# Start-up order of the first graph's products and the last graph's closing residual, spread over PE, ACT, Pool and DVE

A Trainium2 kernel in raw Bass, reviewed for correctness before it was run.

## The reference

~~~python
import numpy as np
import jax
import jax.numpy as jnp
def _softmax(x, axis=-1):
    return jax.nn.softmax(x, axis=axis)
def _gelu(x):
    return jax.nn.gelu(x, approximate=True)
def _silu(x):
    return jax.nn.silu(x)
def _sigmoid(x):
    return jax.nn.sigmoid(x)
def _layernorm(x, axis=-1, eps=1e-05):
    m = jnp.mean(x, axis=axis, keepdims=True)
    v = jnp.var(x, axis=axis, keepdims=True)
    return (x - m) / jnp.sqrt(v + eps)
def _scatter_add(tgt, idx, src, axis=0):
    return tgt.at[idx].add(src)
def _segment_sum(src, seg, n):
    return jax.ops.segment_sum(src, seg, n)
kernel_name = 'mk_adj_resnorm_d2_adj_r2_12f4eb'
def setup_inputs(seed: int=0):
    np.random.seed(seed)
    _w = jnp.asarray
    def _rec_inputs():
        import jax
        import jax.numpy as jnp
        _gk = jax.random.key(seed)
        x = -0.0002928 + 1 * jax.random.normal(jax.random.fold_in(_gk, 1), (16, 512, 256), jnp.float32)
        _w = (1.0 + jnp.arange(512, dtype=jnp.float32)) ** (-0.5)
        _w = _w / _w.mean()
        _pij = jnp.clip(0.0078125 * _w[:, None] * _w[None, :], 0.0, 1.0)
        _a = jax.random.uniform(jax.random.fold_in(_gk, 2), (16, 512, 512)) < _pij
        _a = jnp.logical_or(_a, jnp.eye(512, dtype=bool))
        _af = _a.astype(jnp.float32)
        _af = _af * jax.random.uniform(jax.random.fold_in(_gk, 3), (16, 512, 512), jnp.float32, 0.05, 1)
        adj = _af
        return (x, adj)
    x, adj = _rec_inputs()
    def _L0_gnn_setup():
        import jax, jax.numpy as jnp
        import numpy as np
        N = 4096
        F = 256
        C = 256
        key = jax.random.key(seed)
        k1, k2, k3 = jax.random.split(key, 3)
        X = jax.random.normal(k1, (1, N, F), dtype=jnp.float32)
        A = jax.random.uniform(k2, (1, N, N), dtype=jnp.float32)
        kernel = jax.random.normal(k3, (F, C), dtype=jnp.float32) * (1.0 / np.sqrt(F))
        bias = jnp.zeros((C,), dtype=jnp.float32)
        return {'X': X, 'A': A, 'kernel': kernel, 'bias': bias}
    _L0_gnn_all = _L0_gnn_setup()
    _L0_gnn_in = {k: v for k, v in _L0_gnn_all.items() if k in ('kernel', 'bias')}
    del _L0_gnn_all
    def _L1_gnn_setup():
        import jax, jax.numpy as jnp
        import numpy as np
        B, N, DIN, DOUT, K = (4, 1024, 256, 256, 3)
        key = jax.random.key(seed)
        ks = jax.random.split(key, 8)
        X = jax.random.normal(ks[0], (B, N, DIN), dtype=jnp.float32)
        A = jax.random.uniform(ks[1], (B, N, N), dtype=jnp.float32)
        Wv = jax.random.normal(ks[2], (DIN, DOUT), dtype=jnp.float32) * 0.02
        bv = jax.random.normal(ks[3], (DOUT,), dtype=jnp.float32) * 0.02
        aw = jax.random.normal(ks[4], (2 * DOUT, 1), dtype=jnp.float32) * 0.05
        ab = jax.random.normal(ks[5], (1,), dtype=jnp.float32) * 0.05
        Wk = jax.random.normal(ks[6], (K, DIN, DOUT), dtype=jnp.float32) * 0.02
        bk = jax.random.normal(ks[7], (K, DOUT), dtype=jnp.float32) * 0.02
        return {'X': X, 'A': A, 'Wv': Wv, 'bv': bv, 'aw': aw, 'ab': ab, 'Wk': Wk, 'bk': bk}
    _L1_gnn_all = _L1_gnn_setup()
    _L1_gnn_in = {k: v for k, v in _L1_gnn_all.items() if k in ('Wv', 'bv', 'aw', 'ab', 'Wk', 'bk')}
    del _L1_gnn_all
    return {'x': x, 'adj': adj, 'L0_gnn_kernel': _L0_gnn_in['kernel'], 'L0_gnn_bias': _L0_gnn_in['bias'], 'L1_gnn_Wv': _L1_gnn_in['Wv'], 'L1_gnn_bv': _L1_gnn_in['bv'], 'L1_gnn_aw': _L1_gnn_in['aw'], 'L1_gnn_ab': _L1_gnn_in['ab'], 'L1_gnn_Wk': _L1_gnn_in['Wk'], 'L1_gnn_bk': _L1_gnn_in['bk']}
def reference(x, adj, L0_gnn_kernel, L0_gnn_bias, L1_gnn_Wv, L1_gnn_bv, L1_gnn_aw, L1_gnn_ab, L1_gnn_Wk, L1_gnn_bk):
    import jax
    import jax.numpy as jnp
    def _L0_gnn_ref(X, A, kernel, bias):
        import jax, jax.numpy as jnp
        import numpy as np
        N = 4096
        F = 256
        C = 256
        Ah = A + jnp.eye(A.shape[-1], dtype=A.dtype)[None, :, :]
        dh = jax.lax.rsqrt(jnp.sum(Ah, axis=-1))
        An = dh[:, :, None] * Ah * dh[:, None, :]
        out = jnp.einsum('bnm,bmf,fc->bnc', An, X, kernel) + bias
        return jax.nn.relu(out)
    def _L1_gnn_ref(X, A, Wv, bv, aw, ab, Wk, bk):
        import jax, jax.numpy as jnp
        import numpy as np
        B, N, DIN, DOUT, K = (4, 1024, 256, 256, 3)
        d = Wv.shape[1]
        Xw = X @ Wv + bv
        sj = Xw @ aw[:d, 0]
        si = Xw @ aw[d:, 0]
        e = jax.nn.leaky_relu(sj[:, None, :] + si[:, :, None] + ab[0], negative_slope=0.2)
        alpha_matrix = A * jnp.exp(e)
        transition = alpha_matrix / (jnp.sum(alpha_matrix, axis=-1, keepdims=True) + 1e-12)
        H = jnp.zeros(X.shape[:-1] + (d,), dtype=X.dtype)
        Xk = X
        for k in range(Wk.shape[0]):
            H = H + Xk @ Wk[k] + bk[k]
            Xk = jnp.einsum('bij,bjd->bid', transition, Xk)
        return jax.nn.relu(H)
    x = _layernorm(x + _L0_gnn_ref(x, adj, L0_gnn_kernel, L0_gnn_bias), axis=-1)
    x = _layernorm(x + _L1_gnn_ref(x, adj, L1_gnn_Wv, L1_gnn_bv, L1_gnn_aw, L1_gnn_ab, L1_gnn_Wk, L1_gnn_bk), axis=-1)
    return x
_drawn_inputs = setup_inputs
def setup_inputs(seed=0):
    import zlib
    import numpy as np
    out = dict(_drawn_inputs(seed))
    spreads = {'L0_gnn_bias': (0.0, 0.1)}
    factors = {'L1_gnn_Wv': 2.96, 'L1_gnn_bv': 8.0, 'L1_gnn_aw': 3.019}
    for name, (base, spread) in spreads.items():
        noise = np.random.default_rng([zlib.crc32(name.encode()), seed]).standard_normal(out[name].shape)
        drawn = base * np.exp(spread * noise) if base else spread * noise
        out[name] = jnp.asarray(drawn.astype(out[name].dtype))
    for name, factor in factors.items():
        out[name] = (out[name] * factor).astype(out[name].dtype)
    return out
~~~

## The kernel before

This version passed the check below.

Parts that the change does not touch are left out, as marked.

~~~python
from contextlib import ExitStack
import concourse.bass as bass
from concourse import mybir
F32 = mybir.dt.float32
F32R = mybir.dt.float32r
ALU = mybir.AluOpType
ACT = mybir.ActivationFunctionType
AX_X = mybir.AxisListType.X
P = 128
SLOPE = 0.2
NORM_EPS = 1e-5
SUM_EPS = 1e-12
def graph_layers(nc, x, adj, adj_t, kern, bias, wv, bv, aw, ab, wk, bk, out):
    G, N, F = x.shape
    NB = N // P
    FB = F // P
    FS = NB // FB
    NE = F + 2
    S_J, S_I = F, F + 1
    assert NB == 4 and FB == 2 and G % 2 == 0
    x_rows = x.rearrange("g (b p) f -> (g b) p f", p=P)
    adj_rows = adj.rearrange("g (b p) m -> (g b) p m", p=P)
# ... lines 23 to 26 left out
    with ExitStack() as ctx:
        def sb(name, shape, dt=F32):
            return ctx.enter_context(nc.sbuf_tensor(name, shape, dt))
        def sem(name):
            return ctx.enter_context(nc.semaphore(name))
        agg_ps = [ctx.enter_context(nc.psum_tensor(f"agg_ps{f}", [P, N], F32)) for f in range(FB)]
        ring = [ctx.enter_context(nc.psum_tensor(f"ring{i}", [P, 512], F32)) for i in range(NB)]
        turn_ps = [ctx.enter_context(nc.psum_tensor(f"turn_ps{f}", [P, N], F32)) for f in range(FB)]
# ... lines 35 to 105 left out
        agg_done = sem("agg_done")
        kern_done = sem("kern_done")
        turn_done = sem("turn_done")
        u2_done = sem("u2_done")
        uw1_done = sem("uw1_done")
        uw0_done = sem("uw0_done")
        target_done = sem("target_done")
        sv2_done = sem("sv2_done")
        sv1_done = sem("sv1_done")
        ah_hi_done = sem("ah_hi_done")
        xd_hi_done = sem("xd_hi_done")
        y_hi_done = sem("y_hi_done")
        x1t_hi_done = sem("x1t_hi_done")
        v2_hi_done = sem("v2_hi_done")
        u1_done = sem("u1_done")
        u0_done = sem("u0_done")
        x1_done = sem("x1_done")
        exp_done = sem("exp_done")
        s_hi_done = sem("s_hi_done")
        v1_hi_done = sem("v1_hi_done")
        out_done = sem("out_done")
        last_out_done = sem("last_out_done")
        last_s_done = sem("last_s_done")
        xd_lo_done = sem("xd_lo_done")
        y_lo_done = sem("y_lo_done")
        h0_done = sem("h0_done")
        r0_done = sem("r0_done")
        stat0_done = sem("stat0_done")
        agr0_done = sem("agr0_done")
        eps0_done = sem("eps0_done")
        shift0_done = sem("shift0_done")
        x1t_lo_done = sem("x1t_lo_done")
        score_done = sem("score_done")
        sj_done = sem("sj_done")
        v2_lo_done = sem("v2_lo_done")
        max_done = sem("max_done")
        s_lo_done = sem("s_lo_done")
        sum_done = sem("sum_done")
        inv_done = sem("inv_done")
        v1_done = sem("v1_done")
        v1_lo_done = sem("v1_lo_done")
        h1_done = sem("h1_done")
        r1_done = sem("r1_done")
        stat1_done = sem("stat1_done")
        agr1_done = sem("agr1_done")
        eps1_done = sem("eps1_done")
        shift1_done = sem("shift1_done")
        deg_done = sem("deg_done")
# ... lines 154 to 225 left out
        def _(pe):
            def three_passes(dst, terms, start=True, stop=True):
                for n, (l_hi, l_lo, r_hi, r_lo) in enumerate(terms):
                    pe.matmul(dst[:, 0:r_hi.shape[-1]], l_hi, r_hi, start=(start and n == 0), stop=False)
                    pe.matmul(dst[:, 0:r_lo.shape[-1]], l_hi, r_lo, start=False, stop=False)
                    last = pe.matmul(dst[:, 0:r_hi.shape[-1]], l_lo, r_hi, start=False,
                                     stop=(stop and n == len(terms) - 1))
                return last
            def aggregate(t, between=None, early=False):
                pe.wait_ge(ah_lo_done, t + 4)
                pe.wait_ge(xd_lo_done, t + 4)
                for f in range(FB):
                    if not early:
                        pe.wait_ge(u0_done, t - 8 + FS * (f + 1))
                    cols = slice(f * P, (f + 1) * P)
                    terms = [(xd_hi[:, j, cols], xd_lo[:, j, cols], ah_hi[:, j, :], ah_lo[:, j, :])
                             for j in range(NB)]
                    if f == 0:
                        three_passes(agg_ps[f], terms[:1], stop=False)
                        if between:
                            between()
                        last = three_passes(agg_ps[f], terms[1:], start=False)
                    else:
                        last = three_passes(agg_ps[f], terms)
                    last.then_inc(agg_done, FS)
            def times_kernel(t, first=False):
                pe.wait_ge(y_lo_done, t + 4)
                for i in range(NB):
                    if not first:
                        pe.wait_ge(u1_done, t - 4 + i + 1)
                    rows = slice(i * P, (i + 1) * P)
                    three_passes(ring[i], [(y_hi[:, f, rows], y_lo[:, f, rows], kern_hi[:, f, :], kern_lo[:, f, :])
                                           for f in range(FB)]).then_inc(kern_done, 1)
            def turn_x1(t, k, first=False):
                pe.wait_ge(x1_done, t + 4)
                for f in range(FB):
                    if not first:
                        pe.wait_ge(exp_done if f == 0 else x1t_lo_done, t)
                    for i in range(NB):
                        last = pe.transpose(turn_ps[f][:, i * P:(i + 1) * P], x1[k][:, i, f * P:(f + 1) * P],
                                            ident[:, :])
                    last.then_inc(turn_done, FS)
            def x1_rows(f, i):
                rows = slice(i * P, (i + 1) * P)
                return x1t_hi[:, f, rows], x1t_lo[:, f, rows]
            def times_w2(t, first=False):
                pe.wait_ge(x1t_lo_done, t + 4)
                for i in range(NB):
                    pe.wait_ge(h0_done if first else h1_done, (t + 4 if first else t) - 4 + i + 1)
                    three_passes(ring[i], [(*x1_rows(f, i), w2s_hi[:, f, :], w2s_lo[:, f, :]) for f in range(FB)])\
                        .then_inc(u2_done, 1)
            def times_w1(t):
                for i in range(NB):
                    pe.wait_ge(v2_lo_done, t + i + 1)
                    three_passes(ring[i], [(*x1_rows(f, i), w1_hi[:, f, :], w1_lo[:, f, :]) for f in range(FB)])\
                        .then_inc(uw1_done, 1)
            def times_w0(t, last=False):
                pe.wait_ge(y_lo_done, t + 4 if last else t + 8)
                for i in range(NB):
                    three_passes(spare_ps(i), [(*x1_rows(f, i), w0_hi[:, f, :], w0_lo[:, f, :]) for f in range(FB)])\
                        .then_inc(uw0_done, 1)
            def spread_targets(t):
                pe.wait_ge(score_done, t + 4)
                for i in range(NB):
                    last = pe.transpose(target_ps[:, i * P:(i + 1) * P],
                                        score[:, i, 1:2].to_broadcast([P, P]), ident[:, :])
                last.then_inc(target_done, 4)
            def times_s_v2(t):
                for i in range(NB):
                    pe.wait_ge(h0_done, t + 4 + i + 1)
                    rows = slice(i * P, (i + 1) * P)
                    for j in range(NB):
                        if i == 0:
                            pe.wait_ge(s_lo_done, t + j + 1)
                        done = three_passes(ring[i], [(s_hi[:, j, rows], s_lo[:, j, rows], v2_hi[:, j, :],
                                                       v2_lo[:, j, :])], start=(j == 0), stop=(j == NB - 1))
                    done.then_inc(sv2_done, 1)
            def times_s_v2_by_source(t):
                for j in range(NB):
                    pe.wait_ge(s_lo_done, t + j + 1)
                    for i in range(NB):
                        if j == 0:
                            pe.wait_ge(u1_done, t + i + 1)
                        rows = slice(i * P, (i + 1) * P)
                        done = three_passes(ring[i], [(s_hi[:, j, rows], s_lo[:, j, rows], v2_hi[:, j, :], v2_lo[:, j, :])],
                                            start=(j == 0), stop=(j == NB - 1))
                        if j == NB - 1:
                            done.then_inc(sv2_done, 1)
            def times_s_v1(t, i, sources=range(NB)):
                pe.wait_ge(v1_lo_done, t + sources[-1] + 1)
                pe.wait_ge(v1_done, t + i + 1)
                rows = slice(i * P, (i + 1) * P)
                done = three_passes(ring[i], [(s_hi[:, j, rows], s_lo[:, j, rows], v1_hi[:, j, :], v1_lo[:, j, :])
                                              for j in sources], start=0 in sources, stop=NB - 1 in sources)
                if NB - 1 in sources:
                    done.then_inc(sv1_done, 1)
            def graph(t, k, first=False, last=False):
                times_w2(t, first)
                if last:
                    spread_targets(t)
                else:
                    aggregate(t + 4, between=lambda: spread_targets(t), early=first)
                times_w1(t)
                if not last:
                    times_kernel(t + 4)
                if last:
                    times_w0(t, last)
                    times_s_v2_by_source(t)
                else:
                    times_s_v2(t)
                    times_w0(t)
                if last:
                    for j in range(2):
                        for i in range(NB):
                            times_s_v1(t, i, sources=[j])
                for i in range(NB):
                    times_s_v1(t, i, range(2 if last else 0, NB))
                    if i == 1 and not last:
                        turn_x1(t + 4, 1 - k)
            pe.wait_ge(const_ready, 4)
            aggregate(0, early=True)
            pe.wait_ge(kernel_ready, 1)
            times_kernel(0, first=True)
            turn_x1(0, 0, first=True)
            pe.wait_ge(weights_ready, 1)
            graph(0, 0, first=True)
            with pe.Fori(4, 4 * (G - 2) - 3, 8) as t0:
                for half in range(2):
                    graph(t0 + 4 * half, 1 - half)
            graph(4 * (G - 1), 1, last=True)
        @block.scalar
        def _(act):
            def high_adj(t, k, first=False):
                act.wait_ge(ld_at[k], loaded_at(k, t))
                if not first:
                    act.wait_ge(agg_done, t)
                act.activation(ah_hi[:, :, :], a_t[k][:, :, :], ACT.Copy).then_inc(ah_hi_done, 4)
            def row_sums(t, blocks=NB):
                act.wait_ge(ld_nat, t * 4 + 16)
                for i in range(blocks):
                    act.activation(a_nat[:, i, :], a_nat[:, i, :], ACT.Copy, accum_out=deg[:, i:i + 1])\
                       .then_inc(deg_done, 1)
            def high_xd(t, k, first=False):
                act.wait_ge(ld_x[k], loaded(k, t))
                act.wait_ge(dh_done, t + 4)
                if not first:
                    act.wait_ge(agg_done, t)
                for i in range(NB):
                    act.activation(xd_hi[:, i, :], xin[k][:, i, :], ACT.Copy, scale=dh[k][:, i:i + 1])\
                       .then_inc(xd_hi_done, 1)
            def high_y(t, f):
                act.wait_ge(agg_done, t + FS * (f + 1))
                act.activation(y_hi[:, f, :], agg_ps[f][:, :], ACT.Copy).then_inc(y_hi_done, FS)
            def high_x1t(t):
                for f in range(FB):
                    act.wait_ge(turn_done, t + FS * (f + 1))
                    act.activation(x1t_hi[:, f, :], turn_ps[f][:, :], ACT.Copy).then_inc(x1t_hi_done, FS)
            def high_v2(t):
                for i in range(NB):
                    act.wait_ge(score_done, t + i + 1)
                    act.activation(v2_hi[:, i, 0:F], ring[i][:, 0:F], ACT.Copy).then_inc(v2_hi_done, 1)
            def take_u1(t, i):
                act.wait_ge(uw1_done, t + i + 1)
                act.activation(u1[:, i, :], ring[i][:, 0:F], ACT.Copy).then_inc(u1_done, 1)
            def take_u0(t, i):
                act.wait_ge(uw0_done, t + 2 * (i // 2 + 1))
# ... lines 392 to 397 left out
            def exps(t, j):
# ... lines 399 to 402 left out
                act.activation(exp_b[:, j, :], target_ps[:, :], ACT.Exp, bias=sj_slope[:, j:j + 1], scale=SLOPE)\
                   .then_inc(exp_done, 1)
            def high_s(t, j, by_vector=False):
                if by_vector:
                    act.wait_ge(last_s_done, (j + 1) // 2)
# ... lines 408 to 413 left out
            def norm_out(t, k, first_block, n=2):
                act.wait_ge(shift1_done, t + (first_block + 2 if n == 1 else 4))
                if first_block == 0:
                    act.wait_ge(out_free, t * 4 + 16)
# ... lines 418 to 420 left out
            def graph(t, k, first=False, last=False, ahead=True):
# ... lines 422 to 424 left out
                if last:
                    take_u1(t, 0)
                    high_s(t, 0)
                    for i in range(1, NB):
                        take_u1(t, i)
                    high_s(t, 1, by_vector=True)
                    exps(t, NB - 1)
                    high_s(t, 2)
                    high_s(t, 3, by_vector=True)
                else:
                    high_y(t + 4, 0)
                    exps(t, NB - 1)
# ... lines 437 to 441 left out
                    high_s(t, 2)
                    take_u1(t, 2)
                    high_s(t, 3)
                    take_u1(t, 3)
                if ahead:
                    row_sums(t + 8)
                    high_adj(t + 8, k)
                    high_xd(t + 8, k)
                if last:
                    for i in range(NB):
                        take_u0(t, i)
                    norm_out(t - 4, 1 - k, 0)
                    norm_out(t - 4, 1 - k, 2)
                    for i in range(NB):
                        high_v1(t, i, 1)
                else:
                    high_v1(t, 0, 2)
                    high_v1(t, 2, 1)
                    high_v1(t, 3, 1)
                    norm_x1(t + 4, 1 - k, 0)
                    take_u0(t, 0)
                    norm_x1(t + 4, 1 - k, 1)
                    take_u0(t, 1)
                    norm_x1(t + 4, 1 - k, 2)
                    take_u0(t, 2)
                    norm_x1(t + 4, 1 - k, 3)
                    take_u0(t, 3)
                    if not first:
                        norm_out(t - 4, 1 - k, 0)
                    high_x1t(t + 4)
                    if not first:
                        norm_out(t - 4, 1 - k, 2)
            row_sums(0, blocks=2)
            high_xd(0, 0, first=True)
            for dst, src in ((aw_rep, aw.rearrange("n one -> (n one)")), (bv_rep, bv), (bias0[:, :], bias),
                             (bk_rep, bk), (ab_rep[:, :], ab)):
# ... lines 478 to 496 left out
        def _(dve):
            def low_xd(t, k, first_block):
                for i in range(first_block, first_block + 2):
                    dve.wait_ge(xd_hi_done, t + i + 1)
                    dve.scalar_tensor_tensor(xd_lo[:, i, :], xin[k][:, i, :], dh[k][:, i:i + 1],
                                             xd_hi[:, i, :].bitcast(F32), ALU.mult, ALU.subtract)\
                       .then_inc(xd_lo_done, 1)
            def low_y(t, f):
                dve.wait_ge(y_hi_done, t + FS * (f + 1))
                dve.tensor_tensor(y_lo[:, f, :], agg_ps[f][:, :], y_hi[:, f, :].bitcast(F32), ALU.subtract)\
                   .then_inc(y_lo_done, FS)
            def layer0_out(t, k, i):
                dve.wait_ge(kern_done, t + i + 1)
                dve.scalar_tensor_tensor(h0[:, i, :], ring[i][:, 0:F], dh[k][:, i:i + 1], bias0[:, :],
                                         ALU.mult, ALU.add).then_inc(h0_done, 1)
            def residual0(t, k, i):
                dve.wait_ge(h0_done, t + i + 1)
                dve.scalar_tensor_tensor(r0[:, i, :], h0[:, i, :], 0.0, xin[k][:, i, :],
                                         ALU.max, ALU.add).then_inc(r0_done, 1)
            def layer0_stats(t, i):
                dve.wait_ge(r0_done, t + i + 1)
                dve.bn_stats(stats[0][:, i, :], r0[:, i, :]).then_inc(stat0_done, 1)
            def moments(t, layer, stat_done, agr_done, i0=0, n=NB):
                dve.wait_ge(stat_done, t + i0 + n)
                dve.memset(pace[:, :], 0.0)
                for i in range(i0, i0 + n):
                    dve.bn_aggr(mean_var[layer][:, i, :], stats[layer][:, i, :]).then_inc(agr_done, 1)
            def add_eps(t, layer, agr_done, eps_done, i0=0, n=NB):
                dve.wait_ge(agr_done, t + i0 + n)
                dve.tensor_scalar(var_eps[layer][:, i0:i0 + n], mean_var[layer][:, i0:i0 + n, 1], NORM_EPS, None,
                                  ALU.add).then_inc(eps_done, n)
            def low_x1t(t):
                for f in range(FB):
                    dve.wait_ge(x1t_hi_done, t + FS * (f + 1))
                    dve.tensor_tensor(x1t_lo[:, f, :], turn_ps[f][:, :], x1t_hi[:, f, :].bitcast(F32), ALU.subtract)\
                       .then_inc(x1t_lo_done, FS)
            def take_v2(t):
                for s in range(NB + 1):
                    if s == NB:
                        source_scores(t)
                    if s < NB:
                        dve.wait_ge(u2_done, t + s + 1)
                        dve.tensor_copy(score[:, s, :], ring[s][:, S_J:S_I + 1]).then_inc(score_done, 1)
                    if s >= 1:
                        i = s - 1
# ... lines 542 to 544 left out
            def source_scores(t):
                dve.wait_ge(score_done, t + 4)
                dve.tensor_scalar(sj[:, :], score[:, :, 0], score_bias[:, 0:1], None, ALU.add).then_inc(sj_done, 2)
                dve.tensor_scalar(sj_slope[:, :], score[:, :, 0], score_bias[:, 0:1], SLOPE, ALU.add, ALU.mult)\
                   .then_inc(sj_done, 2)
            def larger_exp(t, j):
                dve.wait_ge(exp_done, t + j + 1)
                dve.tensor_tensor(exp_a[:, j, :], exp_a[:, j, :], exp_b[:, j, :], ALU.max).then_inc(max_done, 1)
            def make_s(t, k, j):
                dve.wait_ge(ld_at[k], loaded_at(k, t))
# ... lines 555 to 561 left out
            def sum_rows(t, i):
                dve.wait_ge(sv2_done, t + i + 1)
                dve.tensor_scalar(row_sum[:, i:i + 1], ring[i][:, F:F + 1], SUM_EPS, None, ALU.add)\
                   .then_inc(sum_done, 1)
            def invert_rows(t, i):
                dve.wait_ge(sum_done, t + i + 1)
                dve.reciprocal(row_inv[:, i:i + 1], row_sum[:, i:i + 1]).then_inc(inv_done, 1)
            def make_v1(t, i):
                dve.wait_ge(inv_done, t + i + 1)
                dve.scalar_tensor_tensor(v1[:, i, :], ring[i][:, 0:F], row_inv[:, i:i + 1], u1[:, i, :],
                                         ALU.mult, ALU.add).then_inc(v1_done, 1)
            def low_v1(t, i, n):
                dve.wait_ge(v1_hi_done, t + i + n)
                dve.tensor_tensor(v1_lo[:, i:i + n, :], v1[:, i:i + n, :], v1_hi[:, i:i + n, :].bitcast(F32),
                                  ALU.subtract).then_inc(v1_lo_done, n)
            def make_h1(t, i):
                dve.wait_ge(sv1_done, t + i + 1)
                dve.wait_ge(u0_bias_done, t + i + 1)
                dve.scalar_tensor_tensor(h1[:, i, :], ring[i][:, 0:F], row_inv[:, i:i + 1], u0[:, i, :],
                                         ALU.mult, ALU.add).then_inc(h1_done, 1)
            def layer1_out(t, k, i, n=1):
                dve.wait_ge(h1_done, t + i + n)
                dve.scalar_tensor_tensor(r1[k][:, i:i + n, :], h1[:, i:i + n, :], 0.0, x1[k][:, i:i + n, :],
                                         ALU.max, ALU.add).then_inc(r1_done, n)
            def layer1_stats(t, k, i):
                dve.wait_ge(r1_done, t + i + 1)
                dve.bn_stats(stats[1][:, i, :], r1[k][:, i, :]).then_inc(stat1_done, 1)
            def shift_by(t, layer, rstd_done, shift_done, i0=0, n=NB):
                dve.wait_ge(rstd_done, t + i0 + n)
                dve.scalar_tensor_tensor(shift[layer][:, i0:i0 + n], mean_var[layer][:, i0:i0 + n, 0], -1.0,
                                         rstd[layer][:, i0:i0 + n], ALU.mult, ALU.mult).then_inc(shift_done, n)
            def norm_block(dst, src, layer, i):
                return dve.tensor_scalar(dst[:, i, :], src[:, i, :], rstd[layer][:, i:i + 1],
                                         shift[layer][:, i:i + 1], ALU.mult, ALU.add)
            def low_adj(t, k, j):
                dve.wait_ge(diag_done, t + 4)
                dve.tensor_tensor(ah_lo[:, j, :], a_t[k][:, j, :], ah_hi[:, j, :].bitcast(F32), ALU.subtract)\
                   .then_inc(low_done, 1)
            def graph(t, k, first=False, last=False, ahead=True):
                take_v2(t)
                if not first:
                    layer1_out(t - 4, 1 - k, 2, n=2)
                    layer1_stats(t - 4, 1 - k, 1)
                larger_exp(t, 0)
                if not first:
                    layer1_stats(t - 4, 1 - k, 2)
                    layer1_stats(t - 4, 1 - k, 3)
                larger_exp(t, 1)
                if last:
                    make_s(t, k, 1)
                if not first:
                    moments(t - 4, 1, stat1_done, agr1_done)
                larger_exp(t, 2)
                if last:
# ... lines 616 to 633 left out
                if not last:
# ... lines 635 to 661 left out
                    low_v1(t, 3, 1)
                else:
                    shift_by(t - 4, 1, rstd1_done, shift1_done)
                    sum_rows(t, 0)
                    invert_rows(t, 0)
                    for i in range(NB):
                        if i < NB - 1:
                            sum_rows(t, i + 1)
                        make_v1(t, i)
                        if i < NB - 1:
                            invert_rows(t, i + 1)
                        if i >= 1:
                            low_v1(t, i - 1, 1)
                    low_v1(t, NB - 1, 1)
                if not first and not last:
                    shift_by(t - 4, 1, rstd1_done, shift1_done)
                if ahead:
                    low_xd(t + 8, k, 0)
                    low_xd(t + 8, k, 2)
                if last:
                    for s in range(NB + 2):
                        if s >= 2:
                            layer1_stats(t, k, s - 2)
                        if s < NB:
                            make_h1(t, s)
                        if 1 <= s <= NB:
                            layer1_out(t, k, s - 1)
                        if s in (3, 5):
                            moments(t, 1, stat1_done, agr1_done, s - 3, 2)
                            add_eps(t, 1, agr1_done, eps1_done, s - 3, 2)
                else:
                    make_h1(t, 0)
                    if ahead:
                        low_adj(t + 8, k, NB - 1)
                    make_h1(t, 1)
                    layer1_out(t, k, 0)
                    layer1_stats(t, k, 0)
                    low_x1t(t + 4)
                    make_h1(t, 2)
                    layer1_out(t, k, 1)
                    make_h1(t, 3)
            dve.memset(v2_hi[:, :, F:F + 1].bitcast(F32), 1.0)
            dve.memset(v2_hi[:, :, F + 1:F + 2].bitcast(F32), 0.0)
            dve.wait_ge(ld_at[0], loaded_at(0, 0))
            dve.tensor_copy(ah_hi[:, :, :], a_t[0][:, :, :]).then_inc(ah_hi_done, 4)
            dve.wait_ge(const_ready, 4)
            dve.tensor_tensor(diag[:, :, :], diagonal(a_t[0], N), on_diagonal, ALU.add).then_inc(diag_done, 2)
            dve.wait_ge(ah_hi_done, 4)
            for half in (slice(0, 2), slice(2, 4)):
                dve.tensor_tensor(ah_lo[:, half, :], a_t[0][:, half, :], ah_hi[:, half, :].bitcast(F32),
                                  ALU.subtract).then_inc(low_done, 2)
                if half.start == 0:
                    dve.wait_ge(ld_nat, 16)
                    dve.tensor_reduce(deg[:, 2:4], a_nat[:, 2:4, :], AX_X, ALU.add).then_inc(deg_done, 2)
            dve.wait_ge(diag_done, 2)
            dve.wait_ge(low_done, 4)
            dve.tensor_copy(diagonal(ah_hi, N), diag[:, :, :]).then_inc(diag_done, 2)
            dve.wait_ge(diag_done, 4)
            dve.tensor_tensor(diagonal(ah_lo, N), diag[:, :, :], diagonal(ah_hi, N).bitcast(F32), ALU.subtract)\
               .then_inc(ah_lo_done, 4)
            low_xd(0, 0, 0)
            low_xd(0, 0, 2)
            dve.wait_ge(ld_kernel, 16)
            dve.tensor_copy(kern_hi[:, :, :], kern_raw).then_inc(set_dve, 1)
            dve.wait_ge(set_dve, 1)
            dve.tensor_tensor(kern_lo[:, :, :], kern_raw, kern_hi[:, :, :].bitcast(F32), ALU.subtract)\
               .then_inc(kernel_ready, 1)
            dve.wait_ge(ld_w, 16 * 4)
            dve.tensor_copy(w1_hi[:, :, :], w1_raw)
            dve.tensor_copy(w0_hi[:, :, :], w0_raw).then_inc(set_dve, 1)
            dve.wait_ge(set_dve, 2)
            dve.tensor_tensor(w1_lo[:, :, :], w1_raw, w1_hi[:, :, :].bitcast(F32), ALU.subtract)
            dve.tensor_tensor(w0_lo[:, :, :], w0_raw, w0_hi[:, :, :].bitcast(F32), ALU.subtract)
            low_y(0, 0)
            dve.wait_ge(ld_rep, 16 * 5)
            done = 2
            for c in range(2):
                for f in range(FB):
                    dve.tensor_tensor_reduce(dots, wv_raw[:, f, :], aw_rep[:, c * F:(c + 1) * F], 1.0, 0.0, ALU.mult,
                                             ALU.add, w2s_raw[:, f, F + c:F + c + 1]).then_inc(set_dve, 1)
                    done += 1
                    dve.wait_ge(set_dve, done)
                dve.tensor_tensor_reduce(dots, bv_rep, aw_rep[:, c * F:(c + 1) * F], 1.0, 0.0, ALU.mult, ALU.add,
                                         bv_dot[:, c:c + 1]).then_inc(set_dve, 1)
                done += 1
                dve.wait_ge(set_dve, done)
            low_y(0, 1)
            dve.scalar_tensor_tensor(score_bias[:, :], bv_dot[:, 0:1], ab_rep[:, :], bv_dot[:, 1:2],
                                     ALU.add, ALU.add)
            dve.tensor_copy(w2s_hi[:, :, :], w2s_raw)
            dve.tensor_tensor(bias1[:, :], bk_rep[:, 0, :], bk_rep[:, 1, :], ALU.add).then_inc(set_dve, 1)
            done += 1
            for s in range(NB + 2):
                if s < NB:
                    layer0_out(0, 0, s)
                if s >= 2:
                    layer0_stats(0, s - 2)
                if 1 <= s <= NB:
                    residual0(0, 0, s - 1)
                if s in (3, 5):
                    moments(0, 0, stat0_done, agr0_done, s - 3, 2)
                    add_eps(0, 0, agr0_done, eps0_done, s - 3, 2)
            for i in (0, 2):
                shift_by(0, 0, rstd0_done, shift0_done, i, 2)
                dve.wait_ge(shift0_done, i + 2)
                norm_block(x1[0], r0, 0, i + 1).then_inc(x1_done, 1)
                if i == 0:
                    dve.wait_ge(set_dve, done)
                    dve.tensor_tensor(w2s_lo[:, :, :], w2s_raw, w2s_hi[:, :, :].bitcast(F32), ALU.subtract)
                    dve.tensor_tensor(bias1[:, :], bias1[:, :], bk_rep[:, 2, :], ALU.add).then_inc(weights_ready, 1)
            low_x1t(0)
            low_xd(4, 1, 0)
            low_xd(4, 1, 2)
            dve.wait_ge(weights_ready, 1)
            graph(0, 0, first=True)
            with dve.Fori(4, 4 * (G - 4) - 3, 8) as t0:
                for half in range(2):
# ... lines 779 to 782 left out
            for i in (0, 2):
                shift_by(4 * (G - 1), 1, rstd1_done, shift1_done, i, 2)
                dve.wait_ge(out_free, 4 * 4 * (G - 1) + 16)
                dve.wait_ge(shift1_done, 4 * (G - 1) + i + 2)
                norm_block(y_out, r1[1], 1, i + 1).then_inc(last_out_done, 1)
        @block.gpsimd
        def _(pool):
            def make_s(t, k, j, last=False):
                if j == 0:
                    pool.wait_ge(ld_at[k], loaded_at(k, t))
                pool.wait_ge(max_done, t + j + 1)
                pool.tensor_tensor(exp_b[:, j, :], a_t[k][:, j, :], exp_a[:, j, :], ALU.mult)\
                    .then_inc(s_done, 2 if last else 1)
            def degrees(t, k):
                pool.wait_ge(deg_done, t + 4)
                pool.tensor_tensor(deg1[:, :], deg[:, :], ones4[:, :], ALU.add).then_inc(deg1_done, 4)
                pool.wait_ge(deg1_done, t + 4)
                pool.tensor_tensor(dh[k][:, :], deg1[:, :], minus_half[:, :], ALU.pow).then_inc(dh_done, 4)
            def add_identity(t, k):
                pool.wait_ge(ld_at[k], loaded_at(k, t))
                pool.wait_ge(ah_lo_done, t)
                pool.tensor_tensor(diag[:, :, :], diagonal(a_t[k], N), on_diagonal, ALU.add).then_inc(diag_done, 2)
            def high_diagonal(t, k):
                pool.wait_ge(ah_hi_done, t + 4)
# ... lines 807 to 817 left out
            def add_bias(t, i):
                pool.wait_ge(u0_done, t + i + 1)
                pool.tensor_tensor(u0[:, i, :], u0[:, i, :], bias1[:, :], ALU.add).then_inc(u0_bias_done, 1)
            def root(t, layer, eps_done, rstd_done, i=0, n=NB):
                pool.wait_ge(eps_done, t + i + n)
                pool.tensor_tensor(rstd[layer][:, i:i + n], var_eps[layer][:, i:i + n], minus_half[:, 0:n], ALU.pow)\
                    .then_inc(rstd_done, n)
            def low_v1(t, i, n):
                pool.wait_ge(v1_hi_done, t + i + n)
                pool.tensor_tensor(v1_lo[:, i:i + n, :], v1[:, i:i + n, :], v1_hi[:, i:i + n, :].bitcast(F32),
                                   ALU.subtract).then_inc(v1_lo_done, n)
            def graph(t, k, first=False, last=False, ahead=True):
                for j in range(0, NB, 2 if last else 1):
                    make_s(t, k, j, last)
# ... lines 832 to 859 left out
            low_adj(4, 1, 0)
            root(0, 0, eps0_done, rstd0_done, 0, 2)
            root(0, 0, eps0_done, rstd0_done, 2, 2)
            low_adj(4, 1, 1)
            low_adj(4, 1, 2)
            low_adj(4, 1, 3)
            low_diagonal(4)
            pool.wait_ge(weights_ready, 1)
            graph(0, 0, first=True)
            with pool.Fori(4, 4 * (G - 4) - 3, 8) as t0:
                for half in range(2):
                    graph(t0 + 4 * half, 1 - half)
            graph(4 * (G - 3), 1)
            graph(4 * (G - 2), 0, ahead=False)
            graph(4 * (G - 1), 1, last=True, ahead=False)
            pool.wait_ge(out_done, 4 * (G - 1))
            root(4 * (G - 1), 1, eps1_done, rstd1_done, 0, 2)
            root(4 * (G - 1), 1, eps1_done, rstd1_done, 2, 2)
_NAMES = ['x', 'adj', 'L0_gnn_kernel', 'L0_gnn_bias', 'L1_gnn_Wv', 'L1_gnn_bv', 'L1_gnn_aw', 'L1_gnn_ab',
          'L1_gnn_Wk', 'L1_gnn_bk']
def kernel(**inputs):
    import numpy as _np
    import concourse.bacc as _bacc
    from concourse import mybir as _mybir
    from concourse.bass_utils import run_bass_kernel_spmd as _run
    nc = _bacc.Bacc("TRN2", target_bir_lowering=False, num_devices=1)
    data = {name: _np.ascontiguousarray(inputs[name]) for name in _NAMES}
    given = [('x', data['x']), ('adj', data['adj']),
             ('adj_t', _np.ascontiguousarray(data['adj'].transpose(0, 2, 1)))]
    given += [(name, data[name]) for name in _NAMES[2:]]
    arrays, args = {}, []
    for name, a in given:
        arrays[f"in_{name}_dram"] = a
        args.append(nc.dram_tensor(f"in_{name}_dram", a.shape, _mybir.dt.from_np(a.dtype), kind="ExternalInput").ap())
    shape = data['x'].shape
    args.append(nc.dram_tensor("out_0_dram", shape, _mybir.dt.float32, kind="ExternalOutput").ap())
# ... lines 896 to 899 left out
~~~

## The change

The change shortens the two ends of the pipeline, where no neighbouring graph hides latency. For the first graph, the kernel product and the W2 product run feature block by feature block over all four `ring` banks. PE can therefore start once the first half of `y_lo` or `x1t_lo` exists, and the DVE set-up work is reordered to suit. For the last graph, the residual of row blocks 0 and 1 moves off DVE: ACT takes the relu of `h1`, Pool adds `x1`, and DVE goes straight to the statistics, while blocks 2 and 3 stay on DVE.

~~~diff
--- before.py
+++ after.py
@@ -125,8 +125,10 @@
         v1_hi_done = sem("v1_hi_done")
         out_done = sem("out_done")
         last_out_done = sem("last_out_done")
         last_s_done = sem("last_s_done")
+        last_relu_done = sem("last_relu_done")
+        last_r1_done = sem("last_r1_done")
         xd_lo_done = sem("xd_lo_done")
         y_lo_done = sem("y_lo_done")
         h0_done = sem("h0_done")
         r0_done = sem("r0_done")
@@ -247,13 +249,19 @@
                         last = three_passes(agg_ps[f], terms[1:], start=False)
                     else:
                         last = three_passes(agg_ps[f], terms)
                     last.then_inc(agg_done, FS)
-            def times_kernel(t, first=False):
+            def first_graph(features, product, done):
+                for f in range(FB):
+                    pe.wait_ge(features, FS * (f + 1))
+                    for i in range(NB):
+                        last = three_passes(ring[i], [product(f, i)], start=(f == 0), stop=(f == FB - 1))
+                        if f == FB - 1:
+                            last.then_inc(done, 1)
+            def times_kernel(t):
                 pe.wait_ge(y_lo_done, t + 4)
                 for i in range(NB):
-                    if not first:
-                        pe.wait_ge(u1_done, t - 4 + i + 1)
+                    pe.wait_ge(u1_done, t - 4 + i + 1)
                     rows = slice(i * P, (i + 1) * P)
                     three_passes(ring[i], [(y_hi[:, f, rows], y_lo[:, f, rows], kern_hi[:, f, :], kern_lo[:, f, :])
                                            for f in range(FB)]).then_inc(kern_done, 1)
             def turn_x1(t, k, first=False):
@@ -267,12 +275,12 @@
                     last.then_inc(turn_done, FS)
             def x1_rows(f, i):
                 rows = slice(i * P, (i + 1) * P)
                 return x1t_hi[:, f, rows], x1t_lo[:, f, rows]
-            def times_w2(t, first=False):
+            def times_w2(t):
                 pe.wait_ge(x1t_lo_done, t + 4)
                 for i in range(NB):
-                    pe.wait_ge(h0_done if first else h1_done, (t + 4 if first else t) - 4 + i + 1)
+                    pe.wait_ge(h1_done, t - 4 + i + 1)
                     three_passes(ring[i], [(*x1_rows(f, i), w2s_hi[:, f, :], w2s_lo[:, f, :]) for f in range(FB)])\
                         .then_inc(u2_done, 1)
             def times_w1(t):
                 for i in range(NB):
@@ -319,9 +327,13 @@
                                               for j in sources], start=0 in sources, stop=NB - 1 in sources)
                 if NB - 1 in sources:
                     done.then_inc(sv1_done, 1)
             def graph(t, k, first=False, last=False):
-                times_w2(t, first)
+                if first:
+                    pe.wait_ge(h0_done, 4)
+                    first_graph(x1t_lo_done, lambda f, i: (*x1_rows(f, i), w2s_hi[:, f, :], w2s_lo[:, f, :]), u2_done)
+                else:
+                    times_w2(t)
                 if last:
                     spread_targets(t)
                 else:
                     aggregate(t + 4, between=lambda: spread_targets(t), early=first)
@@ -344,9 +356,10 @@
                         turn_x1(t + 4, 1 - k)
             pe.wait_ge(const_ready, 4)
             aggregate(0, early=True)
             pe.wait_ge(kernel_ready, 1)
-            times_kernel(0, first=True)
+            first_graph(y_lo_done, lambda f, i: (y_hi[:, f, i * P:(i + 1) * P], y_lo[:, f, i * P:(i + 1) * P],
+                                                 kern_hi[:, f, :], kern_lo[:, f, :]), kern_done)
             turn_x1(0, 0, first=True)
             pe.wait_ge(weights_ready, 1)
             graph(0, 0, first=True)
             with pe.Fori(4, 4 * (G - 2) - 3, 8) as t0:
@@ -453,8 +466,11 @@
                     norm_out(t - 4, 1 - k, 0)
                     norm_out(t - 4, 1 - k, 2)
                     for i in range(NB):
                         high_v1(t, i, 1)
+                    for i in range(2):
+                        act.wait_ge(h1_done, t + i + 1)
+                        act.activation(r1[k][:, i, :], h1[:, i, :], ACT.Relu).then_inc(last_relu_done, 1)
                 else:
                     high_v1(t, 0, 2)
                     high_v1(t, 2, 1)
                     high_v1(t, 3, 1)
@@ -578,14 +594,17 @@
                 dve.wait_ge(sv1_done, t + i + 1)
                 dve.wait_ge(u0_bias_done, t + i + 1)
                 dve.scalar_tensor_tensor(h1[:, i, :], ring[i][:, 0:F], row_inv[:, i:i + 1], u0[:, i, :],
                                          ALU.mult, ALU.add).then_inc(h1_done, 1)
-            def layer1_out(t, k, i, n=1):
+            def layer1_out(t, k, i, n=1, count=None):
                 dve.wait_ge(h1_done, t + i + n)
                 dve.scalar_tensor_tensor(r1[k][:, i:i + n, :], h1[:, i:i + n, :], 0.0, x1[k][:, i:i + n, :],
-                                         ALU.max, ALU.add).then_inc(r1_done, n)
-            def layer1_stats(t, k, i):
-                dve.wait_ge(r1_done, t + i + 1)
+                                         ALU.max, ALU.add).then_inc(r1_done, count or n)
+            def layer1_stats(t, k, i, by_pool=False):
+                if by_pool:
+                    dve.wait_ge(last_r1_done, i + 1)
+                else:
+                    dve.wait_ge(r1_done, t + i + 1)
                 dve.bn_stats(stats[1][:, i, :], r1[k][:, i, :]).then_inc(stat1_done, 1)
             def shift_by(t, layer, rstd_done, shift_done, i0=0, n=NB):
                 dve.wait_ge(rstd_done, t + i0 + n)
                 dve.scalar_tensor_tensor(shift[layer][:, i0:i0 + n], mean_var[layer][:, i0:i0 + n, 0], -1.0,
@@ -678,18 +697,21 @@
                 if ahead:
                     low_xd(t + 8, k, 0)
                     low_xd(t + 8, k, 2)
                 if last:
-                    for s in range(NB + 2):
-                        if s >= 2:
-                            layer1_stats(t, k, s - 2)
-                        if s < NB:
-                            make_h1(t, s)
-                        if 1 <= s <= NB:
-                            layer1_out(t, k, s - 1)
-                        if s in (3, 5):
-                            moments(t, 1, stat1_done, agr1_done, s - 3, 2)
-                            add_eps(t, 1, agr1_done, eps1_done, s - 3, 2)
+                    for i in range(3):
+                        make_h1(t, i)
+                    layer1_stats(t, k, 0, by_pool=True)
+                    make_h1(t, 3)
+                    layer1_out(t, k, 2, count=3)
+                    layer1_stats(t, k, 1, by_pool=True)
+                    layer1_out(t, k, 3)
+                    layer1_stats(t, k, 2)
+                    moments(t, 1, stat1_done, agr1_done, 0, 2)
+                    layer1_stats(t, k, 3)
+                    add_eps(t, 1, agr1_done, eps1_done, 0, 2)
+                    moments(t, 1, stat1_done, agr1_done, 2, 2)
+                    add_eps(t, 1, agr1_done, eps1_done, 2, 2)
                 else:
                     make_h1(t, 0)
                     if ahead:
                         low_adj(t + 8, k, NB - 1)
@@ -731,9 +753,8 @@
             dve.tensor_copy(w0_hi[:, :, :], w0_raw).then_inc(set_dve, 1)
             dve.wait_ge(set_dve, 2)
             dve.tensor_tensor(w1_lo[:, :, :], w1_raw, w1_hi[:, :, :].bitcast(F32), ALU.subtract)
             dve.tensor_tensor(w0_lo[:, :, :], w0_raw, w0_hi[:, :, :].bitcast(F32), ALU.subtract)
-            low_y(0, 0)
             dve.wait_ge(ld_rep, 16 * 5)
             done = 2
             for c in range(2):
                 for f in range(FB):
@@ -744,14 +765,15 @@
                 dve.tensor_tensor_reduce(dots, bv_rep, aw_rep[:, c * F:(c + 1) * F], 1.0, 0.0, ALU.mult, ALU.add,
                                          bv_dot[:, c:c + 1]).then_inc(set_dve, 1)
                 done += 1
                 dve.wait_ge(set_dve, done)
-            low_y(0, 1)
+            low_y(0, 0)
+            dve.tensor_copy(w2s_hi[:, :, :], w2s_raw)
             dve.scalar_tensor_tensor(score_bias[:, :], bv_dot[:, 0:1], ab_rep[:, :], bv_dot[:, 1:2],
                                      ALU.add, ALU.add)
-            dve.tensor_copy(w2s_hi[:, :, :], w2s_raw)
             dve.tensor_tensor(bias1[:, :], bk_rep[:, 0, :], bk_rep[:, 1, :], ALU.add).then_inc(set_dve, 1)
             done += 1
+            low_y(0, 1)
             for s in range(NB + 2):
                 if s < NB:
                     layer0_out(0, 0, s)
                 if s >= 2:
@@ -871,8 +893,11 @@
                     graph(t0 + 4 * half, 1 - half)
             graph(4 * (G - 3), 1)
             graph(4 * (G - 2), 0, ahead=False)
             graph(4 * (G - 1), 1, last=True, ahead=False)
+            for i in range(2):
+                pool.wait_ge(last_relu_done, i + 1)
+                pool.tensor_tensor(r1[1][:, i, :], r1[1][:, i, :], x1[1][:, i, :], ALU.add).then_inc(last_r1_done, 1)
             pool.wait_ge(out_done, 4 * (G - 1))
             root(4 * (G - 1), 1, eps1_done, rstd1_done, 0, 2)
             root(4 * (G - 1), 1, eps1_done, rstd1_done, 2, 2)
 _NAMES = ['x', 'adj', 'L0_gnn_kernel', 'L0_gnn_bias', 'L1_gnn_Wv', 'L1_gnn_bv', 'L1_gnn_aw', 'L1_gnn_ab',
~~~

## The check

The check is the build for the chip, then a run in the instruction-level simulator with its race detector on. The run must end, and the outputs must be finite and agree with the reference within bounds. The ways it can end:

A. it passes
B. a data race: two accesses to the same memory (SBUF, PSUM or DRAM) that nothing orders, a PSUM bank conflict among them
C. a semaphore race: a wait that different increments can meet, or an increment or clear that is not ordered with a wait and can change what the wait sees
D. deadlock or hang: instructions wait on each other for ever, whether the build finds the cycle, the simulator stops, or the run times out
E. NaN or inf turns up in an output or on the way
F. wrong values: finite, but they differ from the reference by more than the check allows
G. a read of memory that was never written or still holds another tile's data, or an access out of bounds
H. the build refuses the kernel: no space, an operand or instruction that the hardware rules do not allow, or a check of the builder such as low-precision accumulation
I. the chip stops the program with an error

## The review, before the run

Take G = 16, NB = 4, FB = 2, FS = 2. The last graph has t = 60 and k = 1.

**Last-graph residual (largest change).**
- `h1`: DVE `make_h1` raises `h1_done` from 60 to 61..64. ACT waits `h1_done, t + i + 1`, so 61 and 62, before reading blocks 0 and 1. Nothing writes `h1` afterwards.
- `r1[1]` reuse: its previous owner is graph 52. ACT's own `norm_out(52, 1, ...)` read it earlier, and a later ACT increment covers that read: DVE waits for the last graph's `v1_hi_done` before it raises the `h1_done` that ACT waits on. DVE's `bn_stats` reads and `layer1_out` writes precede the `h1_done` increment that ACT waits on. The last graph's `norm_out(t - 4, 1 - k, ...)` reads `r1[0]`.
- Relu to Pool: `last_relu_done` has one writer, and Pool waits 1 then 2. The in-place add covers the same partitions and bytes, so no Q7 core reads what another core wrote.
- `x1[1]`: ACT's `norm_x1(t + 4, 1 - k, i)` in graph 56 wrote all four blocks. The later ACT increment of `last_relu_done` orders that before Pool. The index agrees with k = 1.
- Pool to DVE: `last_r1_done` has one writer, and `layer1_stats(..., by_pool=True)` waits 1 then 2.
- Final normalisation: Pool's write reaches ACT through `last_r1_done`, `bn_stats`, and then the chain to `shift1_done`. DVE has already waited for `last_r1_done` 2 before its own `norm_block` of block 1.

**Counts on DVE.**
- `layer1_out(t, k, 2, count=3)` lifts `r1_done` from 60 to 63, and block 3 makes it 64. Stats 2 and 3 wait 63 and 64.
- `stat1_done` reaches 61, 62 and 63 for blocks 0, 1 and 2. `moments(..., 0, 2)` waits 62, and the second call waits 64 after block 3.
- `add_eps` waits `agr1_done` 62 and 64, and `eps1_done` rises by 2 each time, as Pool's `root` expects.

**Deadlock at the tail.**
- ACT reaches the new waits after `take_u0`, `norm_out` and all `high_v1`. PE, `add_bias` and `make_h1` therefore have what they need from ACT.
- DVE issues `make_h1` 0 to 2 before it waits for Pool, so 61 and 62 are reached.
- Pool's `out_done` 60 comes from ACT work ahead of the relu. Pool's `eps1_done` waits follow its own adds. No cycle is found.

**PE `first_graph`.**
- Each `ring[i]` is 512 fp32, one whole bank, so four open groups do not clear each other's written bits. The Trainium skill's PSUM page bounds the clearing to one bank. `start` is set only at f = 0 on the first pass, and `stop` only at f = 1.
- The order of sums per bank is f = 0 then f = 1, as before, so the numerics are unchanged.
- `pe.wait_ge(features, FS * (f + 1))` gives 2 and 4, which matches `low_y` and `low_x1t` adding FS per block. Reads of block 0 touch other bytes than ACT and DVE writes of block 1.
- Reuse of `ring` for W2: `pe.wait_ge(h0_done, 4)` covers all four `layer0_out` reads. The weights are covered by `weights_ready`.
- `kern_done` and `u2_done` still rise once per i, after the last pass of that bank.
- Reaching 4 on `y_lo_done` still protects `agg_ps` before `aggregate(4, early=True)`.
- The later `times_w2` keeps its `h1_done` wait unchanged, and no caller still passes the removed argument.

**DVE set-up order.**
- `score_bias` and `w2s_hi` read results already waited for through `set_dve`. `w2s_lo` still waits for `done`, which follows `w2s_hi` in the queue.
- Reads of the staged raw weights only move earlier relative to `low_y`. If those staging areas share memory with other buffers, the shown order is no looser.
- `y_hi` and the `ld_rep` loads do not depend on `low_y`, so moving it later closes no loop.

**Build.** Relu uses the default bias, ordinary fp32 SBUF operands and legal engines. The ScalarE page of the Trainium skill lists relu in every table set. There are only two more semaphores.

**Least trust:** the ACT-to-Pool-to-DVE hand-over of `r1[1]`, because parts of Pool's last graph are not shown. It must hold no wait on later DVE work, and the previous tail gives no reason for one.

A 91%, B 3%, C 1%, D 2%, E 0.5%, F 1%, G 0.5%, H 0.8%, I 0.2%

Forecast: A.

## The result

The version passed the check.

## An earlier try

An earlier version of this change deadlocked:

~~~text
DeadlockException: Deadlock detected!
simulate(): machine quiescent with 10 timeline(s) still parked — deadlock:
  core 0 I-1904: parked on SemWait { wait: SyncWait { sync_type: semaphore, id: 161, ant_name: Some("shift1_done"), wait_mode: sem_ge_imm, wait_value: Some(62), wait_reg: None }, receive_overhead_ns: 4 }
  core 0 I-217: parked on SemWait { wait: SyncWait { sync_type: semaphore, id: 133, ant_name: Some("out_done"), wait_mode: sem_ge_imm, wait_value: Some(61), wait_reg: None }, receive_overhead_ns: 0 }
  core 0 I-2906: parked on SemWait { wait: SyncWait { sync_type: semaphore, id: 157, ant_name: Some("r1_done"), wait_mode: sem_ge_imm, wait_value: Some(63), wait_reg: None }, receive_overhead_ns: 7 }
  core 0 I-2908: parked on DeviceAcquire { device: Engine { engine: DVE, component: WAIT_STAGE }, role: OTHER, parts: DeviceParts { mask: 65535, mode: 0 } }
  core 0 I-2909: parked on DeviceAcquire { device: Engine { engine: DVE, component: WAIT_STAGE }, role: OTHER, parts: DeviceParts { mask: 65535, mode: 0 } }
  core 0 I-2910: parked on DeviceAcquire { device: Engine { engine: DVE, component: WAIT_STAGE }, role: OTHER, parts: DeviceParts { mask: 65535, mode: 0 } }
[cut]
~~~

From that version to this one:

~~~diff
--- before.py
+++ after.py
@@ -589,22 +589,22 @@
             def low_v1(t, i, n):
                 dve.wait_ge(v1_hi_done, t + i + n)
                 dve.tensor_tensor(v1_lo[:, i:i + n, :], v1[:, i:i + n, :], v1_hi[:, i:i + n, :].bitcast(F32),
                                   ALU.subtract).then_inc(v1_lo_done, n)
             def make_h1(t, i):
                 dve.wait_ge(sv1_done, t + i + 1)
                 dve.wait_ge(u0_bias_done, t + i + 1)
                 dve.scalar_tensor_tensor(h1[:, i, :], ring[i][:, 0:F], row_inv[:, i:i + 1], u0[:, i, :],
                                          ALU.mult, ALU.add).then_inc(h1_done, 1)
-            def layer1_out(t, k, i, n=1):
+            def layer1_out(t, k, i, n=1, count=None):
                 dve.wait_ge(h1_done, t + i + n)
                 dve.scalar_tensor_tensor(r1[k][:, i:i + n, :], h1[:, i:i + n, :], 0.0, x1[k][:, i:i + n, :],
-                                         ALU.max, ALU.add).then_inc(r1_done, n)
+                                         ALU.max, ALU.add).then_inc(r1_done, count or n)
             def layer1_stats(t, k, i, by_pool=False):
                 if by_pool:
                     dve.wait_ge(last_r1_done, i + 1)
                 else:
                     dve.wait_ge(r1_done, t + i + 1)
                 dve.bn_stats(stats[1][:, i, :], r1[k][:, i, :]).then_inc(stat1_done, 1)
             def shift_by(t, layer, rstd_done, shift_done, i0=0, n=NB):
                 dve.wait_ge(rstd_done, t + i0 + n)
                 dve.scalar_tensor_tensor(shift[layer][:, i0:i0 + n], mean_var[layer][:, i0:i0 + n, 0], -1.0,
@@ -696,19 +696,19 @@
                     shift_by(t - 4, 1, rstd1_done, shift1_done)
                 if ahead:
                     low_xd(t + 8, k, 0)
                     low_xd(t + 8, k, 2)
                 if last:
                     for i in range(3):
                         make_h1(t, i)
                     layer1_stats(t, k, 0, by_pool=True)
                     make_h1(t, 3)
-                    layer1_out(t, k, 2)
+                    layer1_out(t, k, 2, count=3)
                     layer1_stats(t, k, 1, by_pool=True)
                     layer1_out(t, k, 3)
                     layer1_stats(t, k, 2)
                     moments(t, 1, stat1_done, agr1_done, 0, 2)
                     layer1_stats(t, k, 3)
                     add_eps(t, 1, agr1_done, eps1_done, 0, 2)
                     moments(t, 1, stat1_done, agr1_done, 2, 2)
                     add_eps(t, 1, agr1_done, eps1_done, 2, 2)
                 else:
~~~

## Why

**The r1_done count, which decided between the two versions.** Take G = 16, so the last graph has t = 60. `r1_done` stands at 60 when that graph's tail starts. Blocks 0 and 1 no longer raise it, because ACT and Pool make them and Pool raises `last_r1_done`. On DVE the code order is `layer1_out` for block 2, `layer1_stats` for block 1, `layer1_out` for block 3, then `layer1_stats(t, k, 2)`, which waits for 63.

In the earlier try the two `layer1_out` calls added 1 each, so the count ended at 62. The tool shows I-2906 parked on `r1_done` with wait value 63. Every producer of the last graph stands before this waiter in DVE's order, so there was no holder and no cycle: two increments were missing. The parked wait on `shift1_done` 62 fits as a consequence. Its producer, the final `shift_by(4 * (G - 1), ...)`, comes after the stuck statistics on DVE. A wait on `out_done` 61 fits the same reading, though the printed code does not show its issuer.

With `layer1_out(t, k, 2, count=3)` the count goes 60, 63, 64, and the waits for 63 and 64 are met by the blocks they name. With the jump, the values 61 and 62 of `r1_done` no longer name blocks 0 and 1. In the printed lines only `layer1_stats` waits on it, and for those blocks it takes the `by_pool` branch.

**The hand-over of r1[1].** ACT waits for `h1_done` 61 and 62, then writes the relu. Pool waits for `last_relu_done` 1 and 2, then adds `x1[1]`. DVE waits for `last_r1_done` 1 and 2. The earlier try got past both `last_r1_done` waits, since the wait for 63 stands after them in DVE's order, so the chain itself already ran. Had DVE kept the old wait for block 0, it would have waited for `r1_done` 61 before the only instructions that raise it above 60, and hung (not run).

**Deadlock order on DVE.** `for i in range(3): make_h1(t, i)` stands before the first wait on `last_r1_done`, so ACT's two waits can be met. A wait on `last_r1_done` placed before `make_h1(t, 0)` would close a cycle through ACT and Pool (not run).

**The PE banks.** `first_graph` keeps four accumulation groups open, one per `ring[i]`. Each ring is `[P, 512]` fp32, a whole bank, and the Trainium skill's page on PSUM limits the clearing of written bits to one bank. `start=(f == 0)` lets the second feature block add to the first. A start on both blocks would have lost the first half of the sum (not run).

**Ring reuse.** The f-outer loop writes all four banks within its first feature block, and `pe.wait_ge(h0_done, 4)` covers all four `layer0_out` reads. The reuse does not hang on that value alone: `first_graph` also waits for `x1t_lo_done` 2 before it writes, and `low_x1t(0)` comes in DVE's order after `residual0` has waited for `h0_done` 4.

**Set-up order.** PE waits for `y_lo_done` 2 and 4, and `low_y` adds `FS` = 2 per block. `w2s_lo` still follows `dve.wait_ge(set_dve, done)`, whose increment comes after `w2s_hi` in DVE's order.

The pass does not show whether the reordering saves time. No run varies the start-up half by itself.

## On a chip

No chip run is shown. The four open accumulation groups in `first_graph` rest on the Trainium skill's PSUM page, which measured on trn2 that a first matmul clears bits only in its own 2 KiB bank, and on the code giving each `ring[i]` one such bank. Any gain in time on the chip rests on nothing shown.

## The review in hindsight

The forecast was right. The deciding step was "lifts `r1_done` from 60 to 63, and block 3 makes it 64. Stats 2 and 3 wait 63 and 64." The earlier try differs from this version in exactly that number and stopped on the wait for 63.

The check could have gone one step further. A semaphore that jumps by 3 no longer names single blocks, so every other wait on `r1_done` has to be looked for. In the printed lines `layer1_stats` is the only one, and the review did not say so.

The review gave least trust to "the ACT-to-Pool-to-DVE hand-over of `r1[1]`". The earlier try shows that hand-over going through; the fragile spot was the old counter that the moved blocks no longer raise. This does not touch the verdict, since the count was worked out.

## What to carry to other kernels

When part of a counted job moves to another engine under a new semaphore, recount the old semaphore: the items that stayed still wait for totals that included the moved ones. The run with increments of 1 ended at 62 against a wait for 63; adding the missing counts to a later instruction cured it. After such a jump, list every wait on that semaphore and check that no value in the gap, and none above it, is taken to mean that a moved item is done.
